# A change to a kernel

A Trainium2 kernel in raw Bass. Each change is traced through the code before it is run; then its result is given, and at the end why.

## The inputs

From the reference program:

~~~python
kernel_name = 'mk_xattn_ffn_d1_seqx_r8_2d0b1d'
~~~

The reference program's inputs, by name, type and shape:

~~~text
x: float32 [64, 64, 256]
ctx_2048: float32 [64, 64, 256]
_lenS2: int32 [64]
L0_xattn_w_q: float32 [256, 256]
L0_xattn_b_q: float32 [256]
L0_xattn_w_k: float32 [256, 256]
L0_xattn_b_k: float32 [256]
L0_xattn_w_v: float32 [256, 256]
L0_xattn_b_v: float32 [256]
L0_xattn_w_k_img: float32 [256, 256]
L0_xattn_b_k_img: float32 [256]
L0_xattn_w_v_img: float32 [256, 256]
L0_xattn_b_v_img: float32 [256]
L0_xattn_w_o: float32 [256, 256]
L0_xattn_b_o: float32 [256]
L0_xattn_g_q: float32 [256]
L0_xattn_g_k: float32 [256]
L0_xattn_g_k_img: float32 [256]
L0_ffn_gate_w: float32 [32, 256]
L0_ffn_Rg: float32 [128, 256]
L0_ffn_Ru: float32 [128, 256]
L0_ffn_Rd: float32 [128, 176]
L0_ffn_Ug: float32 [32, 128, 128]
L0_ffn_Cg: float32 [32, 176, 128]
L0_ffn_Uu: float32 [32, 128, 128]
L0_ffn_Cu: float32 [32, 176, 128]
L0_ffn_Ud: float32 [32, 128, 128]
L0_ffn_Cd: float32 [32, 256, 128]
L0_ffn_s_Rg: float32 [128, 256]
L0_ffn_s_Ug: float32 [128, 128]
L0_ffn_s_Cg: float32 [352, 128]
L0_ffn_s_Ru: float32 [128, 256]
L0_ffn_s_Uu: float32 [128, 128]
L0_ffn_s_Cu: float32 [352, 128]
L0_ffn_s_Rd: float32 [128, 352]
L0_ffn_s_Ud: float32 [128, 128]
L0_ffn_s_Cd: float32 [256, 128]
~~~

## The kernel

This version passes the check below. Parts that the changes do not touch are left out, as marked.

~~~python
from contextlib import ExitStack
import numpy as np
import concourse.bass as bass
from concourse import mybir
F32 = mybir.dt.float32
BF16 = mybir.dt.bfloat16
I32 = mybir.dt.int32
U32 = mybir.dt.uint32
ALU = mybir.AluOpType
ACT = mybir.ActivationFunctionType
AX = mybir.AxisListType
P = 128
BATCH, SEQ, DIM = 64, 64, 256
TOKENS = BATCH * SEQ
TILES = TOKENS // P
CH = DIM // P
HEADS, HD = 16, 16
PAIRS = HEADS // 2
GROUPS, GH = 2, 4
EXPERTS, TOPK = 32, 4
RANK = 128
INNER = 176
HALF = INNER // 2
SHARED = 2 * INNER
SCH = 3
SLAST = SHARED - 2 * P
SPAD = SCH * P
CAP = TOKENS + P
ETILES = (TOKENS * TOPK + EXPERTS * (P - 1)) // P + 1
DUMP = EXPERTS * CAP
FULL = TOKENS * TOPK // P
SPARE = ETILES - FULL
LN_EPS, RMS_EPS = 1e-5, 1e-6
ROW = DIM + 1
RAW = 2 * (RANK + INNER) + RANK + DIM
def live(i, n):
    return not isinstance(i, int) or 0 <= i < n
def past(i, k):
    return not isinstance(i, int) or i >= k
def landed(i, ring, slot, per=16):
    return (i - slot) * (per // ring) + per
def pipeline(eng, lead, stop, total, unroll, body):
    for s in range(lead):
        body(s, s)
    with eng.Fori(0, (stop - lead) // unroll) as g:
        for u in range(unroll):
            body(g * unroll + (lead + u), lead + u)
    for s in range(stop, total):
        body(s, s)
def at(ap, i):
    return ap[i] if isinstance(i, int) else ap[bass.ds(i, 1), :, :].rearrange("t p m -> (t p) m")
def col(tile, i):
    return tile[:, i, :] if isinstance(i, int) else tile[:, bass.ds(i, 1), :].rearrange("p t m -> p (t m)")
def build(nc, a):
    ctx = ExitStack()
    with ctx:
        def sb(name, shape, dt=F32):
            return ctx.enter_context(nc.sbuf_tensor(name, shape, dt))
        def ps(name, shape):
            return ctx.enter_context(nc.psum_tensor(name, shape, F32))
        def sem(name):
            return ctx.enter_context(nc.semaphore(name))
        def sems(name, n=2):
            return [sem(f"{name}{k}") for k in range(n)]
        x1_d = nc.dram_tensor("x1_d", [TILES, P, DIM], F32, kind="Internal").ap()
        xn2t_d = nc.dram_tensor("xn2t_d", [TILES, P, DIM], F32, kind="Internal").ap()
        xs_d = nc.dram_tensor("xs_d", [DUMP + SPARE * P, ROW], F32, kind="Internal").ap()
        yt_d = nc.dram_tensor("yt_d", [TOKENS * TOPK + (EXPERTS + SPARE) * P, DIM], F32, kind="Internal").ap()
# ... lines 69 to 98 left out
        bank4, bank5, bank6, bank7 = (ps(f"bank{k}", [P, 512]) for k in range(4, 8))
# ... lines 100 to 104 left out
        LOOK = 11
        GROUP = 4
        table = sb("table", [1, 2, ETILES + 2 * LOOK + 2], I32)
        counts = sb("counts", [1, EXPERTS], I32)
        def entries(engine, part, first, count, top, why):
            src = part[0:1, first:first + count] if isinstance(first, int) else part[0:1, bass.ds(first, count)]
            return nc.values_load_multi_w_load_instructions(
                src, engines=[engine], min_val=0, max_val=top, skip_runtime_bounds_check_because=why)[1]
        with ExitStack() as cx:
            def asb(name, shape, dt=F32):
                return cx.enter_context(nc.sbuf_tensor(name, shape, dt))
            def asem(name):
                return cx.enter_context(nc.semaphore(name))
# ... lines 118 to 189 left out
            ld_raw = [asem(f"ld_raw{k}") for k in range(2)]
            down_psum, down_kept, up_psum, up_kept = (asem(n) for n in ("down_psum", "down_kept", "up_psum", "up_kept"))
            st_fill = asem("st_fill")
            rows_done = asem("rows_done")
# ... lines 194 to 203 left out
                asem(n) for n in ("qb_done", "kb_done", "v_done", "ssq_done", "msq_done", "rqk_done", "kn_done"))
            qkt_psum, ktm_done, s_psum, smax_done, ssub_done, prob_done = (
                asem(n) for n in ("qkt_psum", "ktm_done", "s_psum", "smax_done", "ssub_done", "prob_done"))
            pt_psum, pt0_done, pt1_done, o_psum, rsum_done, on_done, ot_psum, ot_done, y_psum, xrb_done, x1_done = (
                asem(n) for n in ("pt_psum", "pt0_done", "pt1_done", "o_psum", "rsum_done", "on_done", "ot_psum", "ot_done",
                                  "y_psum", "xrb_done", "x1_done"))
            ln2_st, ln2_mv, ln2_ve, ln2_rstd, xn2_done, x2t_psum, x2t_done = (
                asem(n) for n in ("ln2_st", "ln2_mv", "ln2_ve", "ln2_rstd", "xn2_done", "x2t_psum", "x2t_done"))
            rgu_psum, rgu_done, top_done, ntop_done, topi_done, topif_done, gexp_done, wden_done = (
                asem(n) for n in ("rgu_psum", "rgu_done", "top_done", "ntop_done", "topi_done",
                                  "topif_done", "gexp_done", "wden_done"))
            chosen_done, member_done, r_psum, rowof_done, picked_done, slotf_done, sloti_done, free_done = (
                asem(n) for n in ("chosen_done", "member_done", "r_psum", "rowof_done", "picked_done",
                                  "slotf_done", "sloti_done", "free_done"))
            STEPS = TILES + 6
            LEAD = 8
            x_t = a["x"].rearrange("(t p) d -> t p d", p=P)
            ctx_t = a["ctxt"].rearrange("p c (t k) -> t p c k", k=P)
            def run(eng, body):
                pipeline(eng, LEAD, TILES, STEPS, 2, body)
            KT = -(-ETILES // P)
            assert FULL == P and SPARE == EXPERTS
            total_f = asb("total_f", [P, EXPERTS])
            total_i = asb("total_i", [P, EXPERTS], I32)
            tiles_i = asb("tiles_i", [P, EXPERTS], I32)
            tiles_f = asb("tiles_f", [P, EXPERTS])
            ends = asb("ends", [P, EXPERTS])
            tile_no = asb("tile_no", [P, KT])
            over = asb("over", [P, EXPERTS])
# ... lines 233 to 239 left out
            def at_step(s, n):
                return isinstance(s, int) and s == n
            with nc.Block() as block:
                @block.sync
                def _(sp):
                    def constants(loads, done):
                        for tile, name in loads:
                            src = a[name].broadcast_to([P, DIM]) if name in ("bq", "bk", "bo") else a[name]
                            sp.dma_start(tile[:], src).then_inc(done, 16)
                    def body(s, ph):
                        i, b = s, ph % 2
                        if live(i, TILES):
                            if past(i, 2):
                                sp.wait_ge(xn1_done, i - 1)
                            sp.dma_start(xin[:, b, :], at(x_t, i)).then_inc(ld_x[b], 16)
                        if at_step(s, 0):
                            constants(loads_first, ld_first)
                        if live(i, TILES):
                            if past(i, 2):
                                sp.wait_ge(kv_psum, i - 1)
                            src = ctx_t[i] if isinstance(i, int) else \
# ... lines 261 to 265 left out
                        if live(i, TILES):
                            if past(i, 2):
                                sp.wait_ge(xrb_done, i - 1)
                            sp.dma_start(xres[:, b, :], at(x_t, i)).then_inc(ld_xres[b], 16)
# ... lines 270 to 273 left out
                        i, b = s - 2, ph % 2
                        if live(i, TILES):
                            sp.wait_ge(v_done, i + 1)
                            if past(i, 2):
                                sp.wait_ge(o_psum, i - 1)
                            for n in range(2):
                                for r in range(2):
                                    sp.dma_start(v2[SEQ * r:SEQ * (r + 1), b, n, r, :, :],
                                                 v17[SEQ * n:SEQ * (n + 1), b, r, :, :]).then_inc(v2_in[b], 16)
                        i, b = s - 4, ph % 2
                        if live(i, TILES):
                            sp.wait_ge(x2t_done, i + 1)
                            sp.dma_start(at(xn2t_d, i), xn2t[:, b, :, :].rearrange("p c t -> p (c t)"))\
                                .then_inc(st_x2t[b], 16)
                        e, b = s, ph % 2
                        if live(e, EXPERTS):
                            if past(e, 2):
                                sp.wait_ge(up_psum, e - 1)
                            sp.dma_start(raw[:, b, :], at(a["raw"], e)).then_inc(ld_raw[b], 16)
                        if at_step(s, 0):
                            constants(loads_then, ld_then)
                        if at_step(s, TILES):
                            sp.dma_start(sraw[:, :], a["sraw"]).then_inc(ld_shared, 16)
                            sp.dma_start(srgu_w[:], a["srgu"]).then_inc(ld_shared, 16)
                            sp.dma_start(srd_w[:, 0:2, :], a["srd"][0:2 * P].rearrange("(c p) r -> p c r", p=P))\
                                .then_inc(ld_shared, 16)
                            sp.dma_start(srd_w[0:SLAST, 2, :], a["srd"][2 * P:SHARED]).then_inc(ld_shared, 16)
                        if isinstance(s, int) and TILES <= s < TILES + 4:
                            n = SPARE * P // 4
# ... lines 303 to 313 left out
                def _(pe):
                    def rank(s, ph):
                        i, b = s - 5, (ph - 5) % 2
                        if not live(i, TILES):
                            return
                        if live(s - 3, TILES):
                            pe.wait_ge(on_done, s - 2)
                        pe.wait_ge(member_done, i + 1)
                        nc.tensor.matmul(r_ps, tri_h[:, :], member[:, b, :], start=True, stop=True)
                        nc.tensor.matmul(c_ps, ones_h[:, :], member[:, b, :], start=True, stop=True).then_inc(r_psum, 1)
                    def p_turn(s, ph, r):
# ... lines 325 to 327 left out
                        if r == 0:
                            pe.wait_ge(prob_done, i + 1)
                            if past(i, 1):
                                pe.wait_ge(x1_done, i)
                        else:
# ... lines 333 to 344 left out
                        pe.wait_ge(v2_in[b], landed(i, 2, b, 64))
                        for blk in range(PAIRS):
                            group, c, hp = blk // 4, blk // 2 % 2, blk % 2
                            pair = PAIRS // CH * c + GH // 2 * group + hp
                            for n in range(2):
                                m = nc.tensor.matmul(o_ps[SEQ * n:SEQ * (n + 1), pair, :, :],
                                                     probt[:, b, blk, SEQ * n:SEQ * (n + 1)],
                                                     v2[:, b, n, :, pair, :], start=True, stop=True)
                        m.then_inc(o_psum, 1)
                    def x_turn(s, ph):
                        i, b = s - 1, (ph - 1) % 2
                        if not live(i, TILES):
                            return
                        pe.wait_ge(xn1_done, i + 1)
                        if live(s - 2, EXPERTS):
                            pe.wait_ge(up_kept, s - 1)
                        for c in range(CH):
                            m = nc.tensor.transpose(xnt_ps[:, c, :], xn1[:, b, c * P:(c + 1) * P], ident[:, :])
                        m.then_inc(xnt_psum, 1)
                    def q_in(s, ph):
                        i, b = s - 1, (ph - 1) % 2
                        if not live(i, TILES):
                            return
                        pe.wait_ge(xnt_done, i + 1)
                        for c in range(CH):
                            m = nc.tensor.matmul(q_ps, xn1t[:, b, c, :], wq[:, c, :], start=(c == 0), stop=(c == CH - 1))
                        m.then_inc(q_psum, 1)
                    def kv_in(s, ph):
                        i, b = s - 1, (ph - 1) % 2
                        if not live(i, TILES):
                            return
                        if at_step(s, 1):
                            pe.wait_ge(ld_next, 16 * len(loads_next))
                        if past(i, 1):
                            pe.wait_ge(kb_done, i)
                            pe.wait_ge(v_done, i)
# ... lines 381 to 384 left out
                    def qk_turn(s, ph):
                        i, b = s - 2, ph % 2
                        if not live(i, TILES):
                            return
                        pe.wait_ge(qb_done, i + 1)
                        pe.wait_ge(kn_done, i + 1)
                        for c in range(CH):
                            nc.tensor.transpose(qkt_ps[:, c, :], qb[:, b, c * P:(c + 1) * P], ident[:, :])
                        for c in range(CH):
                            m = nc.tensor.transpose(qkt_ps[:, CH + c, :], kb[:, b, c * P:(c + 1) * P], ident[:, :])
                        m.then_inc(qkt_psum, 1)
                    def scores_ready(s, ph):
                        i = s - 2
                        if not live(i, TILES):
                            return
                        pe.wait_ge(ktm_done, i + 1)
                        if past(i, 1):
                            pe.wait_ge(ssub_done, i)
                    def scores(s, ph):
                        i, b = s - 2, ph % 2
                        if not live(i, TILES):
                            return
                        for c in range(CH):
                            for n in range(2):
                                for g in range(GROUPS):
                                    feats = slice(64 * g, 64 * (g + 1))
                                    m = nc.tensor.matmul(s_ps[SEQ * n:SEQ * (n + 1), g, c * 256:(c + 1) * 256],
                                                         qt[feats, b, c, SEQ * n:SEQ * (n + 1)],
                                                         ktm[feats, b, 2 * c + n, :, :], start=True, stop=True)
                        m.then_inc(s_psum, 1)
                    def x2_turn(s, ph):
                        i, b = s - 4, ph % 2
                        if not live(i, TILES):
                            return
                        pe.wait_ge(xn2_done, i + 1)
                        if past(i, 1):
                            pe.wait_ge(rgu_done, i)
                        if live(s - 1, EXPERTS):
                            pe.wait_ge(down_kept, s)
                        for c in range(CH):
                            m = nc.tensor.transpose(x2t_ps[:, c * P:(c + 1) * P], xn2[:, b, c * P:(c + 1) * P], ident[:, :])
                        m.then_inc(x2t_psum, 1)
                    def rgu_in(s, ph):
                        i, b = s - 4, ph % 2
                        if not live(i, TILES):
                            return
                        pe.wait_ge(x2t_done, i + 1)
                        for c in range(CH):
                            m = nc.tensor.matmul(rgl_ps, xn2t[:, b, c, :], rgu_w[:, c, :], start=(c == 0), stop=(c == CH - 1))
                        m.then_inc(rgu_psum, 1)
                    def o_turn(s, ph):
                        i, b = s - 3, (ph - 3) % 2
                        if not live(i, TILES):
                            return
                        pe.wait_ge(on_done, i + 1)
                        for c in range(CH):
                            m = nc.tensor.transpose(pt_ps[:, c, :], on[:, b, c * P:(c + 1) * P], ident[:, :])
                        m.then_inc(ot_psum, 1)
                    def project(s, ph):
                        i, b = s - 3, (ph - 3) % 2
                        if not live(i, TILES):
                            return
                        pe.wait_ge(ot_done, i + 1)
                        for c in range(CH):
                            m = nc.tensor.matmul(y_ps, ot[:, b, c, :], wo[:, c, :], start=(c == 0), stop=(c == CH - 1))
                        m.then_inc(y_psum, 1)
                    def down_product(s, ph):
                        e, b = s - 1, (ph - 1) % 2
                        if not live(e, EXPERTS):
                            return
                        if live(s - 5, TILES):
                            pe.wait_ge(rgu_done, s - 4)
                        pe.wait_ge(ld_raw[b], landed(e, 2, b))
                        nc.tensor.matmul(down_ps, raw[:, b, o_ud:o_ud + RANK], raw[:, b, o_cd:o_cd + DIM],
                                         start=True, stop=True).then_inc(down_psum, 1)
                    def up_products(s, ph):
                        e, b = s - 1, (ph - 1) % 2
                        if not live(e, EXPERTS):
                            return
                        if live(s - 1, TILES):
                            pe.wait_ge(qb_done, s)
                        nc.tensor.matmul(up_ps[:, 0:INNER], raw[:, b, o_ug:o_ug + RANK],
                                         raw[:, b, o_cg:o_cg + INNER], start=True, stop=True)
                        nc.tensor.matmul(up_ps[:, INNER:2 * INNER], raw[:, b, o_uu:o_uu + RANK],
                                         raw[:, b, o_cu:o_cu + INNER], start=True, stop=True).then_inc(up_psum, 1)
                    def bias_product():
                        pe.wait_ge(set_up, 2 + CH)
                        pe.wait_ge(ld_then, 16 * len(loads_then))
                        for c in range(CH):
                            m = nc.tensor.matmul(bank4[:, 0:DIM], bv_cols[:, c, :], wo[:, c, :],
                                                 start=(c == 0), stop=(c == CH - 1))
                        m.then_inc(bias_psum, 1)
                    def body(s, ph):
                        if at_step(s, 1):
                            pe.wait_ge(ld_first, 16 * len(loads_first))
                        if at_step(s, 3):
# ... lines 481 to 487 left out
                        p_turn(s, ph, 1)
                        kv_in(s, ph)
                        scores_ready(s, ph)
                        x2_turn(s, ph)
                        scores(s, ph)
                        p_times_v(s, ph)
                        rgu_in(s, ph)
                        o_turn(s, ph)
                        up_products(s, ph)
                        rank(s, ph)
                        project(s, ph)
                        if at_step(s, 2):
                            bias_product()
                    run(pe, body)
                    pe.wait_ge(rgu_done, TILES)
                    pe.wait_ge(found_done, 1)
                    for k in range(2):
                        m = nc.tensor.matmul(bank6[0:1, k * P:(k + 1) * P], found[:, k:k + 1],
                                             ident[:, :], start=True, stop=True)
                    m.then_inc(found_psum, 1)
                    pe.wait_ge(ld_shared, 4 * 16)
                    nc.tensor.matmul(bank03[:, 0, 0:SHARED], sraw[:, s_ug:s_ug + RANK], sraw[:, s_cg:s_cg + SHARED],
                                     start=True, stop=True)
                    nc.tensor.matmul(bank03[:, 1, 0:SHARED], sraw[:, s_uu:s_uu + RANK], sraw[:, s_cu:s_cu + SHARED],
                                     start=True, stop=True)
                    nc.tensor.matmul(bank03[:, 2, 0:DIM], sraw[:, s_ud:s_ud + RANK], sraw[:, s_cd:s_cd + DIM],
                                     start=True, stop=True).then_inc(sh_psum, 1)
                @block.scalar
                def _(act):
                    act.wait_ge(preset, 3)
                    def p_keep(s, ph, r, done):
                        i, b = s - 3, (ph - 3) % 2
                        if not live(i, TILES):
                            return
                        act.wait_ge(pt_psum, 2 * i + r + 1)
                        nc.scalar.activation(probt[:, b, 4 * r:4 * r + 4, :], pt_ps, ACT.Copy).then_inc(done, 1)
                    def body(s, ph):
                        if at_step(s, 2):
                            act.wait_ge(set_up, 2 + CH)
                        i, b = s - 1, (ph - 1) % 2
                        if live(i, TILES):
                            act.wait_ge(xnt_psum, i + 1)
                            nc.scalar.activation(xn1t[:, b, :, :], xnt_ps, ACT.Copy).then_inc(xnt_done, 1)
                        e = s - 1
                        if live(e, EXPERTS):
                            act.wait_ge(down_psum, e + 1)
                        i, b = s - 2, ph % 2
                        if live(i, TILES):
                            act.wait_ge(qkt_psum, i + 1)
                            for c in range(CH):
                                nc.scalar.activation(qt[:, b, c, :], qkt_ps[:, c, :], ACT.Copy,
                                                     scale=gqk[:, c:c + 1])
                        p_keep(s, ph, 0, pt0_done)
                        i, b = s - 2, ph % 2
                        if live(i, TILES):
                            kt = qkt_ps[:, CH:2 * CH, :].rearrange("p c (n k) -> p (c n) k", n=2)
                            for g in range(GH):
                                m = nc.scalar.activation(ktm[:, b, :, g, :], kt, ACT.Copy, scale=headmask[:, g:g + 1])
                            m.then_inc(ktm_done, 1)
                        p_keep(s, ph, 1, pt1_done)
                        if live(e, EXPERTS):
                            nc.scalar.activation(col(down_w, e), down_ps, ACT.Copy).then_inc(down_kept, 1)
                        i, b = s - 4, ph % 2
                        if live(i, TILES):
                            act.wait_ge(x2t_psum, i + 1)
                            if past(i, 2):
                                act.wait_ge(st_x2t[b], landed(i, 2, b) - 16)
                            nc.scalar.activation(xn2t[:, b, :, :].rearrange("p c t -> p (c t)"), x2t_ps,
                                                 ACT.Copy).then_inc(x2t_done, 1)
                        i, b = s - 1, (ph - 1) % 2
                        if live(i, TILES):
                            act.wait_ge(qb_done, i + 1)
                            if past(i, 1):
                                act.wait_ge(ssq_done, 2 * i)
                            nc.scalar.activation(squares[:, :], qb[:, b, :], ACT.Square,
# ... lines 563 to 565 left out
                            nc.scalar.activation(squares[:, :], kb[:, b, :], ACT.Square,
                                                 accum_out=ssq[:, b, 1:2]).then_inc(ssq_done, 1)
                            if past(i, 2):
                                act.wait_ge(v2_in[b], landed(i, 2, b, 64) - 64)
                            nc.scalar.activation(
# ... lines 571 to 574 left out
                        if live(i, TILES):
                            act.wait_ge(ntop_done, i + 1)
                            nc.scalar.activation(egate[:, b, :], rgl[:, b, DIM:DIM + EXPERTS], ACT.Exp, bias=ntop[:, b, :],
                                                 accum_out=zsum[:, b, 0:1]).then_inc(gexp_done, 1)
                            nc.scalar.activation(etop[:, b, :], top8[:, b, 0:TOPK], ACT.Exp, bias=ntop[:, b, :],
                                                 accum_out=zsum[:, b, 1:2]).then_inc(gexp_done, 1)
                            act.wait_ge(rgu_done, i + 1)
                            if past(i, 2):
                                act.wait_ge(sc_out[b], landed(i, 2, b, 64) - 64)
                            nc.scalar.activation(rgu[:, b, :, 0:DIM],
                                                 rgl[:, b, 0:DIM].unsqueeze(1).broadcast_to([P, TOPK, DIM]), ACT.Copy)
                            nc.scalar.activation(rgu[:, b, :, DIM:ROW].rearrange("p k o -> p (k o)"), col(names, i),
                                                 ACT.Copy).then_inc(rows_done, 1)
                        i, b = s - 3, (ph - 3) % 2
                        if live(i, TILES):
                            act.wait_ge(ot_psum, i + 1)
                            nc.scalar.activation(ot[:, b, :, :], pt_ps[:, 0:CH, :], ACT.Copy).then_inc(ot_done, 1)
                        e = s - 1
                        if live(e, EXPERTS):
                            act.wait_ge(up_psum, e + 1)
                        i, b = s - 4, ph % 2
                        if live(i, TILES):
                            act.wait_ge(rgu_psum, i + 1)
                            if past(i, 2):
                                act.wait_ge(topi_done, i - 1)
                            nc.scalar.activation(rgl[:, b, :], rgl_ps, ACT.Copy).then_inc(rgu_done, 1)
                        if live(e, EXPERTS):
                            nc.scalar.activation(col(up_w, e), up_ps, ACT.Copy).then_inc(up_kept, 1)
                        i, b = s - 2, ph % 2
                        if live(i, TILES):
                            act.wait_ge(ssub_done, i + 1)
                            pb = prob[:, b, :, :].rearrange("p q k -> p (q k)")
# ... lines 607 to 609 left out
                def _(pool):
                    def scatter(s, ph, first, last):
                        i, b = s - 6, ph % 2
                        if not live(i, TILES):
                            return
                        for k in range(first, last):
                            nc.gpsimd.indirect_dma_start(
                                xs_d, bass.IndirectOffsetOnAxis(sloti[:, b, k:k + 1], 0), rgu[:, b, k, :], None)\
                                .then_inc(sc_out[b], 16)
                    def body(s, ph):
# ... lines 620 to 635 left out
                        if live(i, TILES):
                            if past(i, 2):
                                pool.wait_ge(x1_done, i - 1)
                            if at_step(s, 3):
# ... lines 640 to 652 left out
                def _(dve):
# ... lines 654 to 656 left out
                    def rank_keep(s, ph):
                        i, b = s - 5, (ph - 5) % 2
                        if not live(i, TILES):
                            return
                        dve.wait_ge(r_psum, i + 1)
                        dve.wait_ge(free_done, i + 1)
                        nc.vector.tensor_tensor(rowof[:, b, :], r_ps, free[:, :], ALU.add).then_inc(rowof_done, 1)
                        nc.vector.tensor_tensor(free[:, :], c_ps, free[:, :], ALU.add).then_inc(free_done, 1)
                    def slot_rows(s, ph):
# ... lines 666 to 674 left out
                        dve.wait_ge(slotf_done, i + 1)
                        if past(i, 2):
                            dve.wait_ge(sc_out[b], landed(i, 2, b, 64) - 64)
                        nc.vector.tensor_copy(sloti[:, b, :], slotf[:, b, :]).then_inc(sloti_done, 1)
                    def norm1_stats(s, ph):
                        i, b = s, ph % 2
                        if not live(i, TILES):
                            return
                        dve.wait_ge(ld_x[b], landed(i, 2, b))
                        nc.vector.bn_stats(stats[:, b, :], xin[:, b, :]).then_inc(ln1_st, 1)
                    def norm1_mean(s, ph):
                        i, b = s, ph % 2
                        if live(i, TILES):
                            dve.wait_ge(ln1_st, i + 1)
                        q_bias(s, ph)
                        if not live(i, TILES):
                            return
                        nc.vector.bn_aggr(mean1[:, b, :], stats[:, b, :]).then_inc(ln1_mv, 1)
                        dve.wait_ge(ln1_mv, i + 1)
                        nc.vector.tensor_scalar(mean1[:, b, 1:2], mean1[:, b, 1:2], LN_EPS, None, ALU.add)\
                            .then_inc(ln1_ve, 1)
                    def norm1(s, ph):
                        i, b = s, ph % 2
                        if not live(i, TILES):
                            return
                        dve.wait_ge(ln1_rstd, i + 1)
                        nc.vector.tensor_scalar(xn1[:, b, :], xin[:, b, :], mean1[:, b, 0:1], rstd1[:, b, :],
                                                ALU.subtract, ALU.mult).then_inc(xn1_done, 1)
                    def soft_max(s, ph):
                        i, b = s - 2, ph % 2
                        if not live(i, TILES):
                            return
                        dve.wait_ge(s_psum, i + 1)
                        sv = s_ps.rearrange("p g (h k) -> p (g h) k", k=SEQ)
                        mv = smax[:, b, :, :].rearrange("p g h -> p (g h)")
                        nc.vector.tensor_reduce(mv, sv, AX.X, ALU.max).then_inc(smax_done, 1)
                    def soft(s, ph):
                        i, b = s - 2, ph % 2
                        if not live(i, TILES):
                            return
                        sv = s_ps.rearrange("p g (h k) -> p (g h) k", k=SEQ)
                        mv = smax[:, b, :, :].rearrange("p g h -> p (g h)")
                        dve.wait_ge(smax_done, i + 1)
                        nc.vector.tensor_tensor(
                            prob[:, b, :, :].rearrange("p q (r k) -> p (q r) k", r=2), sv,
                            mv.unsqueeze(2).broadcast_to([P, HEADS, SEQ]), ALU.subtract).then_inc(ssub_done, 1)
                    def q_bias(s, ph):
                        i, b = s - 1, (ph - 1) % 2
                        if not live(i, TILES):
                            return
                        dve.wait_ge(q_psum, i + 1)
                        nc.vector.tensor_tensor(qb[:, b, :], q_ps, bq[:, :], ALU.add).then_inc(qb_done, 1)
                    def k_bias(s, ph):
                        i, b = s - 1, (ph - 1) % 2
                        if not live(i, TILES):
                            return
                        if at_step(s, 1):
                            dve.wait_ge(ld_next, 16 * len(loads_next))
                        dve.wait_ge(kv_psum, i + 1)
                        nc.vector.tensor_tensor(kb[:, b, :], kv_ps[:, 0:DIM], bk[:, :], ALU.add).then_inc(kb_done, 1)
                    def o_norm(s, ph):
                        i, b = s - 3, (ph - 3) % 2
                        if not live(i, TILES):
                            return
                        dve.wait_ge(o_psum, i + 1)
                        nc.vector.reciprocal(rsum[:, b, :, :], o_ps[:, :, :, HD]).then_inc(rsum_done, 1)
                        dve.wait_ge(rsum_done, i + 1)
                        ov = on[:, b, :].rearrange("p (g r d) -> p (g r) d", g=PAIRS, r=2)
                        nc.vector.tensor_tensor(
                            ov, o_ps[:, :, :, 0:HD].rearrange("p g r d -> p (g r) d"),
                            rsum[:, b, :, :].rearrange("p g r -> p (g r)").unsqueeze(2).broadcast_to([P, HEADS, HD]),
                            ALU.mult).then_inc(on_done, 1)
                    def mean_square(s, ph):
                        i, b = s - 1, (ph - 1) % 2
                        if not live(i, TILES):
                            return
                        dve.wait_ge(ssq_done, 2 * i + 2)
                        nc.vector.tensor_scalar(ssq[:, b, :], ssq[:, b, :], 1.0 / DIM, RMS_EPS, ALU.mult, ALU.add)\
                            .then_inc(msq_done, 1)
                    def k_norm(s, ph):
                        i, b = s - 1, (ph - 1) % 2
                        if not live(i, TILES):
                            return
                        dve.wait_ge(rqk_done, i + 1)
                        nc.vector.tensor_scalar(kb[:, b, :], kb[:, b, :], rqk[:, b, 1:2], None, ALU.mult)\
                            .then_inc(kn_done, 1)
                    def gate_top(s, ph):
                        i, b = s - 4, ph % 2
                        if not live(i, TILES):
                            return
                        dve.wait_ge(rgu_done, i + 1)
                        rank_keep(s, ph)
                        logits = rgl[:, b, DIM:DIM + EXPERTS]
                        nc.vector.max(top8[:, b, :], logits).then_inc(top_done, 1)
                        dve.wait_ge(top_done, i + 1)
                        nc.vector.tensor_scalar(ntop[:, b, :], top8[:, b, 0:1], -1.0, None, ALU.mult).then_inc(ntop_done, 1)
                        nc.vector.max_index(top8i[:, b, :], top8[:, b, :], logits).then_inc(topi_done, 1)
# ... lines 772 to 795 left out
                    def gate_weights(s, ph):
                        i, b = s - 5, (ph - 5) % 2
                        if not live(i, TILES):
                            return
                        dve.wait_ge(gexp_done, 2 * i + 2)
                        nc.vector.scalar_tensor_tensor(out=wden[:, b, 0:1], in0=zsum[:, b, 0:1], scalar=1e-20,
                                                       in1=zsum[:, b, 1:2], op0=ALU.mult, op1=ALU.add)\
                            .then_inc(wden_done, 1)
                        dve.wait_ge(wden_done, 2 * i + 1)
                        nc.vector.reciprocal(wden[:, b, 1:2], wden[:, b, 0:1]).then_inc(wden_done, 1)
                        dve.wait_ge(wden_done, 2 * i + 2)
                        nc.vector.tensor_scalar(col(weights, i), etop[:, b, :], wden[:, b, 1:2], None, ALU.mult)
                    def residual(s, ph):
                        i, b = s - 3, (ph - 3) % 2
                        if not live(i, TILES):
                            return
                        dve.wait_ge(y_psum, i + 1)
                        dve.wait_ge(xrb_done, i + 1)
                        if past(i, 2):
                            dve.wait_ge(st_x1[b], landed(i, 2, b) - 16)
                        nc.vector.tensor_tensor(x1[:, b, :], y_ps, xrb[:, b, :], ALU.add).then_inc(x1_done, 1)
                        dve.wait_ge(x1_done, i + 1)
                        nc.vector.bn_stats(stats2[:, b, :], x1[:, b, :]).then_inc(ln2_st, 1)
                    def norm2(s, ph):
                        i, b = s - 3, (ph - 3) % 2
                        if not live(i, TILES):
                            return
                        dve.wait_ge(ln2_rstd, i + 1)
                        nc.vector.tensor_scalar(xn2[:, b, :], x1[:, b, :], mean2[:, b, 0:1], rstd2[:, b, :],
                                                ALU.subtract, ALU.mult).then_inc(xn2_done, 1)
                    def set_up_biases():
                        dve.wait_ge(ld_next, 16 * len(loads_next))
                        nc.vector.tensor_tensor(gqk[:, :], gq[:, :], gk[:, :], ALU.mult).then_inc(set_up, 1)
                        dve.wait_ge(set_up, 1)
                        nc.vector.tensor_scalar(gqk[:, :], gqk[:, :], float(HD) ** -0.5, None, ALU.mult)\
                            .then_inc(set_up, 1)
                        for c in range(CH):
                            nc.vector.tensor_scalar(bv_cols[:, c, :], ones[:, :], bv[:, c:c + 1], None, ALU.mult)\
                                .then_inc(set_up, 1)
                    def body(s, ph):
                        if at_step(s, 1):
                            dve.wait_ge(ld_first, 16 * len(loads_first))
                        if at_step(s, 2):
                            set_up_biases()
                        if at_step(s, 3):
                            dve.wait_ge(ld_then, 16 * len(loads_then))
                            nc.vector.tensor_copy(tri_h[:, :], tri[:, :]).then_inc(halves_done, 1)
                            nc.vector.tensor_copy(ones_h[:, :], ones[:, :]).then_inc(halves_done, 1)
                            nc.vector.tensor_copy(free[:, :], ebase[:, :]).then_inc(free_done, 1)
                            dve.wait_ge(bias_psum, 1)
                            nc.vector.tensor_tensor(bo[:, :], bank4[:, 0:DIM], bo[:, :], ALU.add).then_inc(bo_done, 1)
                        norm1_stats(s, ph)
                        norm1_mean(s, ph)
                        k_bias(s, ph)
                        norm1(s, ph)
                        soft_max(s, ph)
                        mean_square(s, ph)
                        o_norm(s, ph)
                        soft(s, ph)
                        k_norm(s, ph)
                        gate_top(s, ph)
                        if not live(s - 4, TILES):
                            rank_keep(s, ph)
                        residual(s, ph)
                        choose(s, ph)
                        gate_weights(s, ph)
                        norm2(s, ph)
                        slot_rows(s, ph)
                    run(dve, body)
                    done = [0]
                    def step(ins):
                        ins.then_inc(chain, 1)
                        done[0] += 1
                        dve.wait_ge(chain, done[0])
# ... lines 870 to 903 left out
        with ExitStack() as cx:
            def esb(name, shape, dt=F32):
                return cx.enter_context(nc.sbuf_tensor(name, shape, dt))
            def esem(name):
                return cx.enter_context(nc.semaphore(name))
            RING, AHEAD = 4, 8
# ... lines 910 to 930 left out
            N = ETILES
            TURN, UP, HTURN, RDOWN, DOWN, LAG = 3, 5, 7, 9, 11, 12
            tail_out = {mybir.EngineType.SP: esem("tail_out0"), mybir.EngineType.Pool: esem("tail_out1")}
            free_row = {}
            def fill_tail(eng, engine, s, first):
                if not isinstance(s, int) or s >= EXPERTS // 2:
                    return
                if s % GROUP == 0:
                    free_row[engine] = entries(engine, counts, first + s, GROUP, DUMP - P,
                                               "a region's base and at most TOKENS tokens")
                dst = xs_d[bass.ds(free_row[engine][s % GROUP], P), :].rearrange("(a b) d -> a (b d)", a=16)
                eng.dma_start(dst, a["tails"][first + s]).then_inc(tail_out[engine], 16)
            def run_experts(eng, body):
                pipeline(eng, 2 * AHEAD, N, N + LAG, AHEAD, body)
            DEPTH = 4
# ... lines 946 to 969 left out
            def run_combine(eng, body):
                pipeline(eng, 2 * DEPTH, TILES, TILES + 5, 2 * DEPTH, body)
            with nc.Block() as block:
                @block.sync
                def _(sp):
                    first = [None]
                    def expert(s, ph):
                        fill_tail(sp, mybir.EngineType.SP, s, 0)
                        i, b = s, ph % AHEAD
                        if live(i, N):
                            if b % RING == 0:
                                first[0] = entries(mybir.EngineType.SP, table[:, 1, :], i + LOOK, RING,
                                                   DUMP + (SPARE - 1) * P,
                                                   "clamped when the table was made")
                            if past(i, AHEAD):
                                sp.wait_ge(name_done, i - AHEAD + 1)
                            sp.dma_start(xg[:, b, :], xs_d[bass.ds(first[0][b % RING], P), :]).then_inc(ld_xg[b], 16)
# ... lines 987 to 992 left out
                    def combine(s, ph):
                        i, b = s, ph % DEPTH
                        if live(i, TILES):
                            if past(i, DEPTH):
                                sp.wait_ge(rt_psum, i - DEPTH + 1)
                            sp.dma_start(x2t[:, b, :, :].rearrange("p c t -> p (c t)"), at(xn2t_d, i))\
                                .then_inc(ld_x2t[b], 16)
                        i, b = s - 2, (ph - 2) % DEPTH
                        if live(i, TILES):
                            if past(i, DEPTH):
                                sp.wait_ge(sum_done, 3 * (i - DEPTH + 1))
                            sp.dma_start(xr1[:, b, :], at(x1_d, i)).then_inc(ld_x1[b], 16)
# ... lines 1005 to 1017 left out
                def _(pe):
                    owners = [None]
                    def expert(s, ph):
# ... lines 1021 to 1024 left out
                        def weight(w, lag):
                            e = owners[0][DOWN - lag + ph % AHEAD]
                            return w[:, bass.ds(e, 1), :].rearrange("p e n -> p (e n)")
                        i, b = s - DOWN, (ph - DOWN) % 2
                        if live(i, N):
                            pe.wait_ge(rdt_done, i + 1)
                            if past(i, 2):
                                pe.wait_ge(yo_done, 2 * (i - 1))
                            nc.tensor.matmul(y_ps[b], rdt[:, b, :], weight(down_w, DOWN), start=True, stop=True)\
                                .then_inc(ye_psum, 1)
                        i, b = s - RDOWN, (ph - RDOWN) % 2
                        if live(i, N):
                            pe.wait_ge(ht_done, i + 1)
                            if past(i, 1):
                                pe.wait_ge(rdt_done, i)
                            for c in range(2):
# ... lines 1041 to 1059 left out
                        if live(i, N):
                            b = (ph - TURN) % AHEAD
                            pe.wait_ge(ld_xg[b], landed(i, AHEAD, b))
                            if past(i, 1):
                                pe.wait_ge(xgt_done, i)
                            for c in range(2):
# ... lines 1066 to 1069 left out
                    def combine(s, ph):
                        i, b = s - 4, ph % 2
                        if live(i, TILES):
                            if past(i, 2):
                                pe.wait_ge(sum_done, 3 * (i - 2) + 1)
                            pe.wait_ge(srt_done, i + 1)
# ... lines 1076 to 1140 left out
                def _(pool):
                    def expert(s, ph):
                        fill_tail(pool, mybir.EngineType.Pool, s, EXPERTS // 2)
                        i, b = s - LAG, (ph - LAG) % RING
                        if live(i, N):
                            if past(i, RING):
                                pool.wait_ge(fenced, i - RING + 1)
                            pool.wait_ge(yo_done, 2 * i + 2)
                            nc.gpsimd.tensor_tensor(fence[:, b:b + 1], ones[:, 0:1], ones[:, 0:1], ALU.mult)\
                                .then_inc(fenced, 1)
                            nc.gpsimd.indirect_dma_start(
                                yt_d, bass.IndirectOffsetOnAxis(name_i[:, b, :], 0), yo[:, b, :], None)\
                                .then_inc(st_y[b], 16)
                    run_experts(pool, expert)
                    def combine(s, ph):
                        i, b, d = s - 4, ph % 2, ph % DEPTH
                        if live(i, TILES):
                            pool.wait_ge(wts_done, i + 1)
                            pool.wait_ge(ld_got[d], landed(i, DEPTH, d))
                            nc.gpsimd.tensor_tensor(scaled[:, b, :, :], got[:, d, 0:2, :],
                                                    wts[:, d, 0:2].unsqueeze(2).broadcast_to([P, 2, DIM]), ALU.mult)\
                                .then_inc(scaled_done, 1)
                            if past(i, 2):
                                pool.wait_ge(sum_done, 3 * (i - 1))
                            pool.wait_ge(scaled_done, i + 1)
# ... lines 1166 to 1173 left out
                def _(dve):
                    def expert(s, ph):
                        i, b = s - DOWN, (ph - DOWN) % 2
                        if live(i, N):
                            o = (ph - DOWN) % RING
                            dve.wait_ge(ye_psum, i + 1)
                            if past(i, RING):
                                dve.wait_ge(st_y[o], landed(i, RING, o) - 16)
                            nc.vector.tensor_copy(yo[:, o, :], y_ps[b]).then_inc(yo_done, 1)
# ... lines 1183 to 1195 left out
                        if live(i, N):
                            dve.wait_ge(xgt_psum, i + 1)
                            if past(i, AHEAD):
                                dve.wait_ge(yo_done, 2 * (i - AHEAD + 1))
                            nc.vector.tensor_copy(name_f[:, b, :], xg[:, b, DIM:ROW]).then_inc(name_done, 1)
                    run_experts(dve, expert)
                    def combine(s, ph):
# ... lines 1203 to 1210 left out
                        if live(i, TILES):
                            if past(i, 2):
                                o = (ph - 6) % DEPTH
                                dve.wait_ge(st_out[o], landed(i - 2, DEPTH, o))
# ... lines 1215 to 1228 left out
def kernel(**inputs):
# ... lines 1230 to 1232 left out
    def rows(w):
        return w.T.reshape(-1, P, w.shape[0]).transpose(1, 0, 2)
    def feature(v):
        return v.reshape(CH, P).T
    def filler(first, tiles):
        f = np.zeros((tiles, P, ROW), np.float32)
        f[:, :, DIM] = TOKENS * TOPK + first * P + np.arange(tiles * P).reshape(tiles, P)
        return f
# ... lines 1241 to 1245 left out
    arrays = {
# ... lines 1247 to 1252 left out
        "eiota": np.tile(np.arange(EXPERTS, dtype=np.float32), (P, 1)),
        "ebase": np.tile(np.arange(EXPERTS, dtype=np.float32) * CAP, (P, 1)),
# ... lines 1255 to 1274 left out
    for name, v in arrays.items():
        feed["in_" + name] = np.ascontiguousarray(v)
        aps[name] = nc.dram_tensor("in_" + name, v.shape, F32, kind="ExternalInput").ap()
    aps["out"] = nc.dram_tensor("out", [TOKENS, DIM], F32, kind="ExternalOutput").ap()
# ... lines 1279 to 1282 left out
~~~

## The check

Each version is built for the chip and then run in the instruction-level simulator with its race detector on. The run must end, and the outputs must be finite and agree with the reference within bounds. A version can fail by a data race, a semaphore race, a deadlock, NaN or inf, wrong values, a read of memory that it has not written, or a refusal by the build. The simulator fills memory that was never written with NaN and refuses most reads of bytes that still belong to an earlier tile.

## Change 1, to the kernel above

~~~diff
--- before.py
+++ after.py
@@ -215,7 +215,8 @@
             chosen_done, member_done, r_psum, rowof_done, picked_done, slotf_done, sloti_done, free_done = (
                 asem(n) for n in ("chosen_done", "member_done", "r_psum", "rowof_done", "picked_done",
                                   "slotf_done", "sloti_done", "free_done"))
-            STEPS = TILES + 6
+            LATE = 6
+            STEPS = TILES + LATE + 1
             LEAD = 8
             x_t = a["x"].rearrange("(t p) d -> t p d", p=P)
             ctx_t = a["ctxt"].rearrange("p c (t k) -> t p c k", k=P)
@@ -285,7 +286,7 @@
                             sp.wait_ge(x2t_done, i + 1)
                             sp.dma_start(at(xn2t_d, i), xn2t[:, b, :, :].rearrange("p c t -> p (c t)"))\
                                 .then_inc(st_x2t[b], 16)
-                        e, b = s, ph % 2
+                        e, b = s - LATE, (ph - LATE) % 2
                         if live(e, EXPERTS):
                             if past(e, 2):
                                 sp.wait_ge(up_psum, e - 1)
@@ -356,8 +357,9 @@
                         if not live(i, TILES):
                             return
                         pe.wait_ge(xn1_done, i + 1)
-                        if live(s - 2, EXPERTS):
-                            pe.wait_ge(up_kept, s - 1)
+                        e = s - 2 - LATE
+                        if live(e, EXPERTS):
+                            pe.wait_ge(up_kept, e + 1)
                         for c in range(CH):
                             m = nc.tensor.transpose(xnt_ps[:, c, :], xn1[:, b, c * P:(c + 1) * P], ident[:, :])
                         m.then_inc(xnt_psum, 1)
@@ -419,8 +421,9 @@
                         pe.wait_ge(xn2_done, i + 1)
                         if past(i, 1):
                             pe.wait_ge(rgu_done, i)
-                        if live(s - 1, EXPERTS):
-                            pe.wait_ge(down_kept, s)
+                        e = s - 1 - LATE
+                        if live(e, EXPERTS):
+                            pe.wait_ge(down_kept, e + 1)
                         for c in range(CH):
                             m = nc.tensor.transpose(x2t_ps[:, c * P:(c + 1) * P], xn2[:, b, c * P:(c + 1) * P], ident[:, :])
                         m.then_inc(x2t_psum, 1)
@@ -449,20 +452,24 @@
                             m = nc.tensor.matmul(y_ps, ot[:, b, c, :], wo[:, c, :], start=(c == 0), stop=(c == CH - 1))
                         m.then_inc(y_psum, 1)
                     def down_product(s, ph):
-                        e, b = s - 1, (ph - 1) % 2
+                        e, b = s - 1 - LATE, (ph - 1 - LATE) % 2
                         if not live(e, EXPERTS):
                             return
                         if live(s - 5, TILES):
                             pe.wait_ge(rgu_done, s - 4)
+                        elif past(e, 1):
+                            pe.wait_ge(down_kept, e)
                         pe.wait_ge(ld_raw[b], landed(e, 2, b))
                         nc.tensor.matmul(down_ps, raw[:, b, o_ud:o_ud + RANK], raw[:, b, o_cd:o_cd + DIM],
                                          start=True, stop=True).then_inc(down_psum, 1)
                     def up_products(s, ph):
-                        e, b = s - 1, (ph - 1) % 2
+                        e, b = s - 1 - LATE, (ph - 1 - LATE) % 2
                         if not live(e, EXPERTS):
                             return
                         if live(s - 1, TILES):
                             pe.wait_ge(qb_done, s)
+                        elif past(e, 1):
+                            pe.wait_ge(up_kept, e)
                         nc.tensor.matmul(up_ps[:, 0:INNER], raw[:, b, o_ug:o_ug + RANK],
                                          raw[:, b, o_cg:o_cg + INNER], start=True, stop=True)
                         nc.tensor.matmul(up_ps[:, INNER:2 * INNER], raw[:, b, o_uu:o_uu + RANK],
@@ -499,6 +506,7 @@
                         if at_step(s, 2):
                             bias_product()
                     run(pe, body)
+                    pe.wait_ge(down_kept, EXPERTS)
                     pe.wait_ge(rgu_done, TILES)
                     pe.wait_ge(found_done, 1)
                     for k in range(2):
@@ -528,7 +536,7 @@
                         if live(i, TILES):
                             act.wait_ge(xnt_psum, i + 1)
                             nc.scalar.activation(xn1t[:, b, :, :], xnt_ps, ACT.Copy).then_inc(xnt_done, 1)
-                        e = s - 1
+                        e = s - 1 - LATE
                         if live(e, EXPERTS):
                             act.wait_ge(down_psum, e + 1)
                         i, b = s - 2, ph % 2
@@ -589,7 +597,7 @@
                         if live(i, TILES):
                             act.wait_ge(ot_psum, i + 1)
                             nc.scalar.activation(ot[:, b, :, :], pt_ps[:, 0:CH, :], ACT.Copy).then_inc(ot_done, 1)
-                        e = s - 1
+                        e = s - 1 - LATE
                         if live(e, EXPERTS):
                             act.wait_ge(up_psum, e + 1)
                         i, b = s - 4, ph % 2
@@ -847,11 +855,11 @@
                         norm1_stats(s, ph)
                         norm1_mean(s, ph)
                         k_bias(s, ph)
-                        norm1(s, ph)
                         soft_max(s, ph)
                         mean_square(s, ph)
                         o_norm(s, ph)
                         soft(s, ph)
+                        norm1(s, ph)
                         k_norm(s, ph)
                         gate_top(s, ph)
                         if not live(s - 4, TILES):
~~~

### Trace

1. The diff, in order:
   - `LATE = 6`, and `STEPS` goes from 38 to 39.
   - SP's `raw` load takes `e = s - LATE` (`raw`, `ld_raw`, `up_psum`).
   - `x_turn` waits on `up_kept` with `e = s - 2 - LATE`.
   - `x2_turn` waits on `down_kept` with `e = s - 1 - LATE`.
   - `down_product` and `up_products` take `e = s - 1 - LATE` and gain `elif` waits (`down_ps`, `up_ps`).
   - PE gains `pe.wait_ge(down_kept, EXPERTS)` after its run.
   - ACT's two `e` become `s - 1 - LATE` (`down_w`, `up_w`).
   - DVE's `norm1` moves behind `soft` (`xn1`, `xn1_done`).

2. Trip counts. TILES = 32 and EXPERTS = 32. Steps 0 to 7 are ints, the loop covers 8 to 31 (12 trips of 2), and 32 to 38 are ints. SP loads e = s-6: e = 0 at step 6, 2 to 25 in the loop, 31 at step 37. PE and ACT take e = s-7: 0 at step 7, 1 to 24 in the loop, 31 at step 38. `live` returns True for every symbolic step, and every symbolic e is in range. All 32 experts are covered once, and 39 steps are exactly enough.

3. Slots. The loop starts at 8 and unrolls by 2, so ph parity equals s parity. SP uses `(ph - LATE) % 2`, the parity of e. PE uses `(ph - 1 - LATE) % 2`, also the parity of e. `landed(e, 2, b)` gives 16 for e = 0 and 1, 32 for e = 2 and 3, and 256 for e = 30 and 31. Each slot receives 16 loads of 16, so 256 is reachable.

4. Can SP overwrite `raw` too early? For e = 2 at step 8 the wait is `up_psum >= 1`: expert 0's up product is complete. Its down product is earlier on PE, and the Trainium skill's TensorE page states that matmuls complete in program order. For e = 31 at step 37 the wait is 30, so experts 0 to 29 are finished and slot 1, last held by 29, is free. Two loads never share one unfinished slot count, because the next load into a slot follows a PE product that waited for the full count. No semaphore race appears here.

5. Does `x_turn` still protect `up_ps`? At step 8 it waits for `up_kept >= 1`; step 7 wrote expert 0. At step 20, e = 12 and the wait is 13, while the product of step 19 is expert 12. At step 32, e = 24 and the wait is 25. Then `up_products` at 32 waits for `qb_done >= 32`, so the last q read is over. Step 33 has no x tile: e = 26, and the `elif` waits for `up_kept >= 26`, which covers expert 25. Step 38 waits for 31, covering expert 30. Closed by `pe.wait_ge(up_kept, e)`.

6. Does anything leave `down_ps` exposed? At step 7, `down_product` waits for `rgu_done >= 3`, tile 2 of the previous step, and then `x2_turn` waits for `down_kept >= 1`. At step 20 the waits are `rgu_done >= 16` and `down_kept >= 14`. At step 35, `x2_turn` for tile 31 waits for `down_kept >= 29`. At step 36, e = 29 waits for `rgu_done >= 32`, which ACT raises after keeping expert 28. Steps 37 and 38 take the `elif`: `down_kept >= 30` and `>= 31`. The bank is released each time.

7. ACT takes expert e at the same step as PE. The first `e` is not reassigned before `col(down_w, e)`, and the second is set again before `up_w`. Values match: at step 38 it waits for `down_psum >= 32`, keeps it, waits for `up_psum >= 32`, keeps it.

8. Is there a cycle in the tail? PE at 37 waits for `down_kept >= 30`, which ACT gives at step 36 after PE's own step-36 down product. PE at 38 needs `up_kept >= 31`, given by ACT at step 37 after `up_psum >= 31`, issued by PE at 37. After the run `down_kept >= 32` needs only `down_psum >= 32`. SP's load for 31 needs `up_psum >= 30`, from PE's step 36. No cycle.

9. First steps without experts: did expert waits also order something else? `bias_product` writes `bank4` at step 2. The removed early `up_kept` waits concern ACT's expert copies, which no longer exist there. DVE reads `bank4` at step 3 after `bias_psum`. PE's step-3 guard is partly left out, but the diff does not alter it.

10. After the run PE writes `bank6[0:1, ...]`, then `bank03[:, 0..2, ...]`. The bank aliases are left out. Before the change `rgu_done >= 32` came from ACT's step 35, after both last expert copies (step 32). Now the copies of expert 31 fall at step 38. `down_kept >= 32` closes the down copy. ACT's `up_ps` copy comes later, and no printed PE line waits for `up_kept >= 32`. If `up_ps` lay in banks 0 to 2 of `bank03`, the shared matmuls could meet that copy; the Trainium skill's PSUM page requires ordering by bank and quadrant. The `qb_done` and `up_kept` waits suggest that `up_ps` shares space with q or xnt, yet the printed lines do not place those in `bank03`. `s_ps`, two banks wide, must be there; the others remain open. No fault is shown, but the risk stays.

11. `norm1` behind `soft`. Could the waits now in front of it need its output? `s_psum` at step s comes from tile s-2, `ssq_done` from tile s-1, `o_psum` from tile s-3. PE's step s needs `xn1_done >= s`, given at DVE's step s-1. SP's `xin` load at step s needs s-1. Nothing up to `soft` needs tile s's `xn1`. DVE step 0 goes straight to `norm1`, since the others are not live.

12. Operands of the moved `norm1`: `mean1` and `rstd1` are behind `ln1_rstd`. The slot `xn1[:, b]` was last read by `x_turn` of tile s-2. `q_bias` earlier in the same DVE step waits for `q_psum >= s`, which follows that transpose on PE. `xin[:, b]` is refilled only after `xn1_done >= s+1`. On the other side, `soft` still follows `smax_done`, and `k_norm` follows `rqk_done`. No dependency relied on the old position.

13. Weighing: slots, counts, tail waits and the moved normalization agree. The riskiest new access is the `up_ps` copy of expert 31 beside the shared matmuls. The sibling hazard on `bank6` is covered by `pe.wait_ge(down_kept, EXPERTS)`, but the `up_ps` one depends on unprinted aliases. With no printed line giving a conflict, the forecast is a pass, with a PSUM data race as the main alternative.

Verdict before the run: it passes the check (chance of passing: 66 in 100).

### Result

The version passed the check. It also gave the right result on a Trainium2 chip.

## Why change 1 passed

A near version failed with a data race:

~~~text
PsumBankConflict: PSUM bank conflict (core 0): PE WRITE(bank7) and the earlier Activation READ(bank7) both use PSUM bank 7, partitions 0-31, and nothing orders them: the earlier instruction is Activation instruction #694 and engine PE is only synchronized with Activation instructions through #693.
Prior Instruction I-1672 : ACT Activation out=[dt.float32@up_w_set+9856:[[11264, 128], [1, 352]]] in=[dt.float32@bank7_set:[[512, 128], [1, 352]], 0, 1, 0] func=ActivationFunctionType.Copy  update:S[up_kept]++1
[cut]
~~~

From that version to this one:

~~~diff
--- before.py
+++ after.py
@@ -458,4 +458,6 @@
                         if live(s - 5, TILES):
                             pe.wait_ge(rgu_done, s - 4)
+                        elif past(e, 1):
+                            pe.wait_ge(down_kept, e)
                         pe.wait_ge(ld_raw[b], landed(e, 2, b))
                         nc.tensor.matmul(down_ps, raw[:, b, o_ud:o_ud + RANK], raw[:, b, o_cd:o_cd + DIM],
@@ -467,4 +469,6 @@
                         if live(s - 1, TILES):
                             pe.wait_ge(qb_done, s)
+                        elif past(e, 1):
+                            pe.wait_ge(up_kept, e)
                         nc.tensor.matmul(up_ps[:, 0:INNER], raw[:, b, o_ug:o_ug + RANK],
                                          raw[:, b, o_cg:o_cg + INNER], start=True, stop=True)
~~~

The easiest place to break is the tail, where the expert work now outlives the token tiles. `x_turn`'s `up_kept` wait ends after step 32. At steps 33 to 35 `rgu_in`, ahead of `up_products`, still waits for `x2t_done` of the same step. ACT raises that after the previous step's `up_w` copy. At step 36 `rgu_in` is no longer live, and `live(s - 1, TILES)` is false, so without the `elif` nothing printed holds expert 29's up product behind expert 28's copy.

The message shows this. The copy writes `up_w_set+9856`, and 9856 / 352 = 28; it reads `bank7_set`, 352 columns, so `up_ps` lies in bank 7. The PE instruction is not named; it is likely expert 29's product at step 36. PE is synchronized only through Activation #693, the instruction before that copy.

`pe.wait_ge(up_kept, e)` in the `elif` asks for 29 at step 36, which is the increment of expert 28's copy. Steps 37 and 38 ask for 30 and 31. The rule that two engines on one PSUM bank and quadrant must be ordered comes from the message and the Trainium skill's PSUM page.

The trace in hindsight. The forecast was right. Step 5 decided it: its tail wait `up_kept` is one of the two `elif` waits that the near version lacks, and the one that guards bank 7. It tested steps 33 and 38 but not 36, the first step where that wait is indispensable.

Step 13 is false in "The riskiest new access is the `up_ps` copy of expert 31 beside the shared matmuls": the message puts that copy in bank 7, while the matmuls after the run write `bank6` and `bank03`. The access that the near version's run showed to be at risk is most likely expert 29's up product against expert 28's copy. This also settles step 10's doubt about `up_ps` in `bank03`.

Steps 9, 10 and 13 rested partly on left-out aliases or guards, step 10's "must be there" for `s_ps` being a guess. The other recounted waits agree with the code.

To carry over. When one stream of work in a shared pipeline is delayed past another, find, for each reused PSUM bank, the first tail step where none of the other stream's waits covers the previous reader, and check that the bank still waits there for that reader's completion count.
